# A change to a kernel

A Trainium2 kernel in raw Bass. Each change is traced through the code before it is run; then its result is given, and at the end why.

## The inputs

From the reference program:

~~~python
kernel_name = 'mk_adaln_ffn_d4_seqx_r8_6ba9fa'
~~~

The reference program's inputs, by name, type and shape:

~~~text
x: float32 [64, 32, 128]
cond_8: float32 [64, 8]
L0_cond_weight: float32 [8, 128, 128]
L0_cond_mask: float32 [128, 128]
L0_cond_bias: float32 [128]
L0_ffn_Wg: float32 [8, 128]
L0_ffn_ln_scale: float32 [8, 128]
L0_ffn_ln_bias: float32 [8, 128]
L0_ffn_W1: float32 [8, 128, 32]
L0_ffn_b1: float32 [8, 32]
L0_ffn_W2: float32 [8, 32, 128]
L0_ffn_b2: float32 [8, 128]
L1_cond_skill_gate: float32 [8, 128, 512]
L1_cond_skill_up: float32 [8, 128, 512]
L1_cond_skill_down: float32 [8, 512, 128]
L1_cond_shared_gate: float32 [128, 512]
L1_cond_shared_up: float32 [128, 512]
L1_cond_shared_down: float32 [512, 128]
L1_ffn_gate_w: float32 [128, 32]
L1_ffn_shared_gate_w: float32 [128, 256]
L1_ffn_shared_up_w: float32 [128, 256]
L1_ffn_shared_down_w: float32 [256, 128]
L1_ffn_routed_gate_w: float32 [32, 128, 256]
L1_ffn_routed_up_w: float32 [32, 128, 256]
L1_ffn_routed_down_w: float32 [32, 256, 128]
L2_cond_W_base: float32 [128, 128]
L2_cond_b_base: float32 [128]
L2_cond_As: float32 [8, 16, 128]
L2_cond_Bs: float32 [8, 128, 16]
L2_ffn_weight: float32 [128, 128]
L2_ffn_ln_gamma: float32 [128]
L2_ffn_ln_beta: float32 [128]
L3_cond_W_up: float32 [8, 256, 128]
L3_cond_b_up: float32 [8, 256]
L3_cond_W_gate: float32 [8, 256, 128]
L3_cond_b_gate: float32 [8, 256]
L3_cond_W_down: float32 [8, 128, 256]
L3_cond_b_down: float32 [8, 128]
L3_ffn_k0: bool [256, 512]
L3_ffn_k1: bool [512, 512]
L3_ffn_k2: bool [512, 128]
L3_ffn_s0: float32 []
L3_ffn_s1: float32 []
L3_ffn_s2: float32 []
~~~

## The kernel

This version passes the check below. Parts that the changes do not touch are left out, as marked.

~~~python
from contextlib import ExitStack
import numpy as np
import concourse.bass as bass
from concourse import mybir
F32 = mybir.dt.float32
F32R = mybir.dt.float32r
BF16 = mybir.dt.bfloat16
I32 = mybir.dt.int32
U8 = mybir.dt.uint8
ALU = mybir.AluOpType
ENGINE = mybir.EngineType
ACT = mybir.ActivationFunctionType
AX_X = mybir.AxisListType.X
P = 128
NSEQ, SEQ = 64, 32
NTOK = NSEQ * SEQ
NT = NTOK // P
SPT = P // SEQ
CH = 512
NC = NTOK // CH
TPC = CH // P
E = 8
H0 = 32
I1 = 512
EF, IF = 32, 256
I3 = 256
R2 = 16
# ... lines 28 to 32 left out
GF = NT + EF - 1
# ... lines 34 to 40 left out
B1, BF = I1 // P, IF // P
EARLY = NC // 2
UNIT_G1 = NC * B1
UNIT_FS = UNIT_G1 + G1
UNIT_FR = UNIT_FS + EARLY * BF
UNIT_FT = UNIT_FR + GF
# ... lines 47 to 93 left out
        self.sem, self.n = sem, 0
# ... lines 95 to 105 left out
def at_least(e, sem, value):
    if value > 0:
        e.wait_ge(sem, value)
def bc(ap, n):
    return ap.unsqueeze(2).broadcast_to([ap.shape[0], ap.shape[1], n])
def bm(ap, m):
    return ap.unsqueeze(1).broadcast_to([ap.shape[0], m, ap.shape[1]])
def split(ap, m):
    return ap.rearrange("p (m n) -> p m n", m=m)
# ... lines 115 to 118 left out
def block(b):
    return slice(b * P, (b + 1) * P)
def chunk(c):
    return slice(c * CH, (c + 1) * CH)
def run(chain):
    for _ in chain:
# ... lines 125 to 133 left out
    core = Core()
    core.nc, core.ctx, core.A, core.out = nc, ctx, A, out
    core.where32, core.where16 = where32, where16
    core.S = Signals(nc, ctx)
    memory(core)
    return core
def memory(core):
# ... lines 141 to 146 left out
    def put(name, shape, dt=F32, at=top):
        tensor = nc.alloc_sbuf_tensor_at(name, shape, dt, offset=at[0])
        at[0] += -(-int(np.prod(shape[1:])) * size_of[dt] // 32) * 32
        return tensor
    core.cst = put("cst", [P, sum(n for _, n in core.where32.values())])
    core.csb = put("csb", [P, sum(n for _, n in core.where16.values())], BF16)
    core.xT = put("xT", [P, NTOK])
    core.mixT = put("mixT", [P, NTOK + 2 * P])
    core.small = put("small", [P, 2048])
    core.scratch = put("scratch", [P, 1088])
    core.ints = put("ints", [P, 1024], I32)
    core.hotb1 = put("hotb1", [P, E], BF16)
    core.hotb3 = put("hotb3", [P, E], BF16)
    core.at1 = put("at1", [P, SPT * G1], BF16)
    core.at3 = put("at3", [P, SPT * G3], BF16)
    core.xg = put("xg", [P, RINGX, P])
    core.gated = put("gated", [P, 2, I1])
    core.hid = put("hid", [P, 3, I1])
    core.compared = put("compared", [P, NT * EF])
    core.hotF = put("hotF", [P, NT * EF], BF16)
    core.upto = put("upto", [P, (2 + EF) * NT], BF16)
    core.shared1 = put("shared1", [P, W1C])
    core.sharedF = put("sharedF", [P, W1F])
# ... lines 170 to 176 stand in the diff
    core.s3 = put("s3", [P, 3])
    core.w3 = put("w3", [P, RING3, W3C])
    ring, feed = top[0], top[0] + RING1 * W1C * 4
    core.w1 = put("w1", [P, RING1, W1C])
    core.wf = put("wf", [P, RINGF, W1F], at=[ring])
    core.bhi = put("bhi", [P, 2, 4 * CH], F32R, at=[ring])
    core.blo = put("blo", [P, 2, 4 * CH], F32R, at=[ring + 8 * CH * 4])
    assert max(16 * CH * 4, RINGF * W1F * 4) <= RING1 * W1C * 4
    at = [feed]
    core.l0w = put("l0w", [P, (E + 1) * P], at=at)
    core.maskT = core.l0w[:, E * P:]
    core.cond_all = put("cond_all", [P, E * NSEQ], at=at)
    core.scaled = put("scaled", [P, 2, E, CH], at=at)
    core.l0p = put("l0p", [P, L0P], at=at)
    core.w10, core.w20 = core.l0p[:, 0:E * H0], split(core.l0p[:, E * H0:E * H0 + 2 * P], 2)
    core.lnsT, core.wg0, core.b10, core.l0b = (core.l0p[:, L0P - b:L0P - a] for a, b in (
        (E + 3, 3 * E + 3), (3, E + 3), (1, 3), (0, 1)))
    core.b10s = put("b10s", [P, 2], at=at)
    core.w10s = put("w10s", [P, E * H0], at=at)
    core.w10b = put("w10b", [P, E * H0], at=at)
    core.b20 = put("b20", [E, 3 * P], at=at)
    core.b20p = put("b20p", [E, 3 * P], BF16, at=at)
    core.oh0 = put("oh0", [P, NT * E], BF16, at=at)
    core.ohT = put("ohT", [E, NTOK], BF16, at=at)
    core.gated0 = put("gated0", [P, 2, CH], at=at)
    core.h0 = put("h0", [P, 2, 2, CH], at=at)
    core.yT = put("yT", [P, NTOK], at=at)
    core.xhat = put("xhat", [P, NT, P], at=at)
    assert at[0] <= end, (at[0], end)
    at = [feed]
    core.mix_rows = put("mix_rows", [P, NT, P], at=at)
    core.sorted_rows = put("sorted_rows", [P, NT, P], at=at)
    core.sortedT = put("sortedT", [P, NTOK], at=at)
    core.routed = put("routed", [P, NTOK], at=at)
    there = [at[0]]
    core.lanes_hot = put("lanes_hot", [P, NT, P], BF16, at=there)
    core.tiles_hot = put("tiles_hot", [P, NT, 2 * NT], BF16, at=there)
    core.rows2 = put("rows2", [P, NT, P], at=at)
    assert there[0] <= at[0]
    core.xn = put("xn", [P, NTOK], at=at)
# ... lines 217 to 222 stand in the diff
    assert at[0] <= end, (at[0], end)
    at = [feed]
    core.ahi = put("ahi", [P, 2, 4 * CH], F32R, at=at)
    core.alo = put("alo", [P, 2, 4 * CH], F32R, at=at)
    core.uhi = put("uhi", [P, NTOK], F32R, at=at)
    core.ulo = put("ulo", [P, NTOK], F32R, at=at)
    core.uT = core.mixT
    core.x_out = split(core.mixT[:, 0:NTOK], NT)
    core.bank = [core.ctx.enter_context(nc.psum_tensor(f"bank{i}", [P, CH], F32)) for i in range(8)]
    core.small_at = core.ints_at = 0
    def dram(name, n):
        return nc.dram_tensor(name, [n, P], F32).ap()
    core.mix_dram = dram("mix_dram", NTOK)
    core.routed_dram = dram("routed_dram", NTOK)
    small_tiles(core)
def c32(core, name, rows=P):
    at, n = core.where32[name]
    return core.cst[0:rows, at:at + n]
def c16(core, name, rows=P):
    at, n = core.where16[name]
    return core.csb[0:rows, at:at + n]
def some(core, n):
    core.small_at += n
    assert core.small_at <= core.small.shape[1], core.small_at
    return core.small[:, core.small_at - n:core.small_at]
# ... lines 248 to 252 left out
def small_tiles(core):
    core.cond2, core.condT, core.gate_w, core.halves = some(core, E), some(core, NSEQ), some(core, EF), some(core, NT)
    core.minus1, core.ex, core.warm = some(core, 1), some(core, E), some(core, 1)
    core.wpair, core.hpair, core.hfirst = some(core, 1), some(core, E), some(core, E)
    core.wones, core.atf = core.scratch[:, 0:P], core.scratch[:, P:P + SPT * G1]
    core.route1, core.route3 = Core(), Core()
    for r, groups in ((core.route1, G1), (core.route3, G3)):
# ... lines 260 to 262 left out
        r.upto, r.place = some(core, E), some(core, 1)
        r.src, r.dst, r.first = some_ints(core, SPT * groups), some_ints(core, SPT * groups), some_ints(core, groups)
    core.scale1 = some(core, SPT * G1)
    core.var = [some(core, TPC) for _ in range(2 * NC)]
    core.rstd = [some(core, TPC) for _ in range(2 * NC)]
    core.stats0, core.best0, core.stats2 = some(core, 6 * NT), some(core, NT), some(core, 6 * NT)
# ... lines 269 to 275 stand in the diff
    core.last_scale = some(core, 1)
def entries(core, engine, table, first, n, most):
    return core.nc.values_load_multi_w_load_instructions(
        table[0:1, first:first + n], engines=(engine,), min_val=0, max_val=most,
# ... lines 280 to 288 left out
def sync_program(core, e):
    A, S = core.A, core.S
    e.dma_start(core.xT[:, chunk(0)], A["xT"][:, chunk(0)]).then_inc(S["got_xT0"], 16)
    e.dma_start(core.cond_all[:, :], A["cond_all"].partition_broadcast(P)).then_inc(S["got_cond_all"], 16)
    e.dma_start(core.cond2[0:NSEQ, :], A["cond"]).then_inc(S["got_cond"], 16)
    e.dma_start(core.cond2[NSEQ:P, :], A["cond"]).then_inc(S["got_cond"], 16)
    e.dma_start(core.xT[:, chunk(2)], A["xT"][:, chunk(2)]).then_inc(S["got_xT2"], 16)
# ... lines 296 to 302 stand in the diff
    e.dma_start(core.sharedF[:, :], A["w1f"][0]).then_inc(S["got_sharedF"], 16)
    e.wait_ge(S["route_first"], 1)
    for g in range(G1):
        if g >= RING1:
            e.wait_ge(S["down"], UNIT_G1 + g - RING1 + 1)
        row, = entries(core, ENGINE.SP, core.route1.first, g, 1, E * P)
        e.dma_start(core.w1[:, g % RING1, :], rows_of(A["w1c"])[bass.ds(row, P), :]).then_inc(S[f"got_w1_{g % RING1}"], 16)
        if g == RING1:
            e.wait_ge(S["x1"], NC)
            for name, at, n in (("k0", 0, 2 * F3), ("k1", 2 * F3, 4 * F3), ("k2", 6 * F3, 4 * P)):
                e.dma_start(core.kraw[:, at:at + n], A[name]).then_inc(S["got_k"], 16)
# ... lines 314 to 316 left out
    for c in range(NC):
        e.wait_ge(S["mix_rows"], c + 1)
        e.dma_start(tiles_of(core.mix_dram[c * CH:(c + 1) * CH]), core.mix_rows[:, c * TPC:(c + 1) * TPC, :]).then_inc(S["kept_mix"], 16)
    e.wait_ge(S["firstF"], 1)
    e.wait_ge(S["down"], UNIT_FS)
    for p in range(GF):
# ... lines 323 to 327 left out
        e.dma_start(core.wf[:, p % RINGF, :], rows_of(A["w1f"])[bass.ds(row, P), :]).then_inc(pair_ring(core, p)[0], 16)
    e.wait_ge(S["unsorted"], 16 * NT)
    e.wait_ge(S["sourceF"], 1)
    for c in range(NC):
        e.dma_start(core.rows2[:, c * TPC:(c + 1) * TPC, :], tiles_of(core.routed_dram[c * CH:(c + 1) * CH])).then_inc(S[f"back_{c}"], 16)
# ... lines 333 to 335 left out
    for c in range(NC):
        e.wait_ge(S["turned4"], c + 1)
        e.dma_start(tiles_of(core.out)[:, c * TPC:(c + 1) * TPC, :], core.x_out[:, c * TPC:(c + 1) * TPC, :]).then_inc(S["stored"], 16)
    e.wait_ge(S["stored"], 16 * NC)
def sync_third(core, e, i):
    row, = entries(core, ENGINE.SP, core.route3.first, i, 1, (E - 1) * P)
    e.dma_start(core.w3[:, i % RING3, :], rows_of(core.A["w3c"])[bass.ds(row, P), :]).then_inc(core.S[f"got_w3_{i % RING3}"], 16)
def gpsimd_program(core, e):
    S = core.S
    e.memset(core.halves, -0.5).then_inc(S["halves"], 1)
    e.wait_ge(S["got_l0p"], 16)
    e.tensor_tensor(split(core.w10s[:, :], E), split(core.w10, E), bc(core.lnsT[:, 0:E], H0), ALU.mult).then_inc(S["w10s"], 1)
    e.tensor_tensor(split(core.w10b[:, :], E), split(core.w10, E), bc(core.lnsT[:, E:2 * E], H0), ALU.mult).then_inc(S["w10b"], 1)
# ... lines 349 to 357 left out
    e.memset(core.routed[:, :], 0.0).then_inc(S["routed_zero"], 1)
# ... lines 359 to 364 left out
    for t in range(NT):
        e.wait_ge(S["sink"], SINK_FR + t + EF)
        e.indirect_dma_start(core.routed_dram, bass.IndirectOffsetOnAxis(core.sourceF[:, t:t + 1], 0),
                             core.routed[:, block(t)], None).then_inc(S["unsorted"], 16)
# ... lines 369 to 375 left out
def gpsimd_power(core, e, n):
    e.wait_ge(core.S["var"], n + 1)
    e.tensor_tensor(core.rstd[n], core.var[n], core.halves[:, 0:TPC], ALU.pow).then_inc(core.S["rstd"], 1)
def gpsimd_columns(core, e, r, g):
    for s, at in enumerate(entries(core, ENGINE.Pool, r.src, SPT * g, SPT, NTOK - SEQ)):
        made = e.tensor_copy(core.xg[:, g % RINGX, s * SEQ:(s + 1) * SEQ], core.xT[:, bass.ds(at, SEQ)])
# ... lines 382 to 390 left out
def transposes(core, e, k, of):
    for t in range(TPC):
        last = e.transpose(core.bank[k][:, block(t)], of(t), c32(core, "ident"))
    return last
def tensor_maps(core, e):
    S, bank = core.S, core.bank
# ... lines 397 to 409 left out
def tensor_routing(core, e):
    S, b = core.S, core.bank[7]
    for _ in range(13):
        yield
    for nth, r in ((1, core.route1), (2, core.route3)):
        W = SPT * r.groups
# ... lines 416 to 424 left out
        e.matmul(b[:, E:2 * E], c16(core, "ones"), r.hotb[:, :], start=True, stop=True).then_inc(S["route_ranks"], 1)
# ... lines 426 to 429 left out
        made = e.matmul(b[0:1, 160:160 + W], c16(core, "ones")[:, 0:1], r.at[:, :], start=True, stop=True)
# ... lines 431 to 441 left out
    e.matmul(b[:, NSEQ:NSEQ + 1], c32(core, "ones"), core.absw, start=True, stop=True).then_inc(S["prepared2"], 1)
def tensor_layer0(core, e, c):
    S, bank = core.S, core.bank
    i = c % 2
    b0, b1, b2, b3 = (4 * i + k for k in range(4))
# ... lines 447 to 460 left out
        made = e.matmul(bank[b2][:, t * E:(t + 1) * E], core.yT[:, tile[t]], core.wg0, start=True, stop=True)
    made.then_inc(S["logits0"], 1)
    at_least(e, S["x1"], c - 1)
    transposes(core, e, b1, lambda t: core.yT[:, tile[t]]).then_inc(S["y_turned"], 1)
# ... lines 465 to 472 left out
        made = e.transpose(half[:, block(t)], core.oh0[:, j * E:(j + 1) * E], c16(core, "ident"))
# ... lines 474 to 479 left out
    transposes(core, e, b3, lambda t: core.xhat[:, c * TPC + t, :]).then_inc(S["xhat_turned"], 1)
    yield
    for h, k, k2 in ((0, b0, b2), (1, b3, b1)):
# ... lines 483 to 490 left out
        e.matmul(bank[k][:, :], core.w10s[:, block(h)], core.yT[:, chunk(c)], start=True, stop=True).then_inc(S["up0"], 1)
# ... lines 492 to 497 left out
    to = bank[b1][:, :]
# ... lines 499 to 501 left out
        made = e.matmul(to, core.b20p[:, block(n)], core.ohT[:, chunk(c)], start=False, stop=n == 2)
    made.then_inc(S["out0"], 1)
def tensor_first(core, e, n, w, width, xT, wide):
    S, bank = core.S, core.bank
# ... lines 506 to 513 left out
        made = e.matmul(bank[u][:, at + b * P:at + (b + 1) * P], w[:, width + b * P:width + (b + 1) * P], xT, start=True, stop=True)
    made.then_inc(S["gu"], 1)
def tensor_first_shared(core, e, n, w, b, width, xT):
    S, bank = core.S, core.bank
    e.matmul(bank[n % 2][:, :], w[:, block(b)], xT, start=True, stop=True)
    e.matmul(bank[2 + n % 2][:, :], w[:, width + b * P:width + (b + 1) * P], xT, start=True, stop=True).then_inc(S["gu"], 1)
def tensor_mixture1(core, e):
    S, bank = core.S, core.bank
# ... lines 522 to 537 left out
    def second_products(n):
        e.wait_ge(S["hid"], n + 1)
# ... lines 540 to 565 left out
def tensor_ffn1(core, e):
    S, bank = core.S, core.bank
    def shared_first(n, c, b):
        e.wait_ge(S["hid"], n - 1)
# ... lines 570 to 572 left out
    def shared_second(n, s, b):
        if b == 0:
            e.wait_ge(S["sink"], s - 1)
        e.wait_ge(S["hid"], n + 1)
        e.matmul(bank[4 + s % 2][:, :], core.sharedF[:, 2 * IF + b * P:2 * IF + (b + 1) * P], core.hid[:, n % 3, :],
                 start=b == 0, stop=b == BF - 1).then_inc(S["down"], 1)
    core.tensor_shared_first, core.tensor_shared_second = shared_first, shared_second
# ... lines 580 to 584 left out
    def turn_mixture(c):
        if c == 0:
            e.wait_ge(S["prepared2_read"], 1)
        at_least(e, S["mix_rows"], c)
        transposes(core, e, 7, lambda t: core.mixT[:, block(c * TPC + t)]).then_inc(S["mix_turned"], 1)
    e.wait_ge(S["sink"], SINK_FS)
    for j in range(NT):
        made = e.matmul(split(bank[6][:, :], EF)[:, :, j], core.mixT[:, block(j)], core.gate_w, start=True, stop=True)
    made.then_inc(S["logitsF"], 1)
    first_products(0)
    turn_mixture(0)
    first_products(1)
    e.wait_ge(S["uptoF"], 1)
    for k in range(3):
        e.matmul(bank[5][0:EF, k:k + 1], split(core.upto[:, (2 - k) * NT:(2 - k + EF) * NT], EF)[:, :, NT - 1],
                 c16(core, "ones")[:, 0:1], start=True, stop=True)
    e.matmul(bank[6][:, :], c16(core, "not_before"), core.hotF[:, :], start=True, stop=False)
# ... lines 602 to 609 stand in the diff
            e.wait_ge(S["lanes_hot"], 1 + j // (NT // 2))
        made = e.matmul(bank[6][:, 0:2 * NT], core.lanes_hot[:, j, :], core.tiles_hot[:, j, :], start=j == 0, stop=j == NT - 1)
    made.then_inc(S["sourced"], 1)
    e.wait_ge(S["ofpair"], 1)
    for k in range(3):
        made = e.matmul(bank[5][:, 64 * (k + 1):64 * (k + 1) + GF], core.ofpair[:, block(k - 1)] if k else c32(core, "ones", EF),
# ... lines 616 to 622 left out
    def turn(t):
# ... lines 624 to 629 left out
        e.transpose(bank[6 + t % 2][:, 0:P], core.sorted_rows[:, t, :], c32(core, "ident")).then_inc(S["sorted_turned"], 1)
    def first_pair(p):
        n = UNIT_FR + p
        got, earlier = pair_ring(core, p)
        e.wait_ge(got, 16 * (earlier + p // RINGF + 1))
        e.wait_ge(S["hid"], n - 1 if p < 2 else n - 3)
# ... lines 636 to 638 left out
    def second_pair(p):
        n, s = UNIT_FR + p, SINK_FR + p
        e.wait_ge(S["sink"], s - 1)
        e.wait_ge(S["hid"], n + 1)
        for b in range(BF):
            made = e.matmul(bank[4 + s % 2][:, 0:P], core.hid[:, n % 3, block(b)], core.wf[:, p % RINGF, 2 * IF + b * P:2 * IF + (b + 1) * P],
                            start=b == 0, stop=b == BF - 1)
        made.then_inc(S["down"], 1)
    turn(0)
    turn(1)
    for p in range(GF + 2):
        if p + 2 < NT:
            turn(p + 2)
        if p < GF:
# ... lines 653 to 659 stand in the diff
        core.tensor_shared_first(UNIT_FT + m, EARLY + m // BF, m % BF)
    def second_products(m):
        core.tensor_shared_second(UNIT_FT + m, SINK_FT + m // BF, m % BF)
    def turn_back(c):
# ... lines 664 to 682 stand in the diff
        for t in range(TPC):
# ... lines 684 to 719 stand in the diff
        e.wait_ge(S["clipped"], c + 1)
        e.matmul(bank[c][:, :], core.wq[:, :], core.xn[:, chunk(c)], start=True, stop=True).then_inc(S["quantised"], 1)
def tensor_mixture3(core, e):
    S, bank = core.S, core.bank
    def first_products(i):
# ... lines 725 to 727 left out
        e.wait_ge(S["hid"], n - 3)
# ... lines 729 to 731 left out
    def second_products(i):
        n = UNIT_G3 + i
        at_least(e, S[f"sink3_{i % 2}"], i // 2 - 1)
        e.wait_ge(S["hid"], n + 1)
# ... lines 736 to 760 left out
def tensor_ffn3(core, e):
    S, bank = core.S, core.bank
    for what, c, f in ffn3_order():
# ... lines 764 to 772 left out
        if what == "turn":
            e.wait_ge(S["x4"], c + 1)
            transposes(core, e, 6 + c % 2, lambda t: core.xT[:, block(c * TPC + t)]).then_inc(S["x4_turned"], 1)
# ... lines 776 to 792 left out
def scalar_program(core, e):
    A, S = core.A, core.S
    e.dma_start(core.l0w[:, :], A["l0w"]).then_inc(S["got_l0w"], 16)
    e.dma_start(core.l0p[:, :], A["l0p"]).then_inc(S["got_l0p"], 16)
    e.dma_start(core.xT[:, chunk(1)], A["xT"][:, chunk(1)]).then_inc(S["got_xT1"], 16)
    e.dma_start(core.xT[:, chunk(3)], A["xT"][:, chunk(3)]).then_inc(S["got_xT3"], 16)
    e.dma_start(core.b20[:, 0:P], A["b20"]).then_inc(S["got_b20"], 16)
    e.dma_start(core.csb[:, :], A["csb"]).then_inc(S["got_csb"], 16)
    e.dma_start(core.condT[0:E, :], A["condT"]).then_inc(S["got_kept"], 16)
    e.dma_start(core.gate_w, A["gate_w"]).then_inc(S["got_kept"], 16)
# ... lines 803 to 809 left out
def scalar_maps(core, e):
    S = core.S
    for c in range(NC):
        for _ in range(E // 2 - 1):
# ... lines 814 to 817 left out
        e.activation(core.yT[:, chunk(c)], core.bank[4 * (c % 2)][:, :], ACT.Identity, bias=core.l0b[:, 0:1],
                     scale=1.0).then_inc(S["yT"], 1)
        yield
def scalar_routing(core, e):
    S = core.S
    for _ in range(10):
# ... lines 824 to 826 left out
    e.activation(core.ex, core.cond2, ACT.Exp, bias=core.minus1, scale=1.0).then_inc(S["ex"], 1)
def scalar_layer0(core, e, c):
    S, bank = core.S, core.bank
    i = c % 2
    b0, b1, b2, b3 = (4 * i + k for k in range(4))
# ... lines 832 to 834 left out
    e.activation(core.ohT[:, chunk(c)], bank[b2][0:E, 0:CH // 2].bitcast(BF16), ACT.Copy).then_inc(S["ohT"], 1)
    e.wait_ge(S["xhat_turned"], c + 1)
    e.activation(core.yT[:, chunk(c)], bank[b3][:, :], ACT.Copy).then_inc(S["xh_turned"], 1)
    yield
    for h, k in ((0, b0 if c < 3 else b3), (1, b3)):
# ... lines 840 to 845 left out
        e.activation(core.gated0[:, h, :], bank[k][:, :], ACT.Gelu, bias=core.b10s[:, h:h + 1], scale=1.0).then_inc(S["gelu0"], 1)
    yield
def scalar_gate(core, e, n, width, func, k):
    S = core.S
    at_least(e, S["hid"], n - 1)
    e.wait_ge(S["gu"], n + 1)
    e.activation(core.gated[:, n % 2, 0:width], core.bank[k][:, 0:width], func).then_inc(S["gated"], 1)
def scalar_mixture1(core, e):
    for n in range(UNIT_FS):
        scalar_gate(core, e, n, CH, ACT.Gelu_apprx_tanh, n % 2)
        yield
def scalar_ffn1(core, e):
    S, bank = core.S, core.bank
    def rows_of_mixture(c):
        e.wait_ge(S["mix_turned"], c + 1)
        if c == 0:
            e.wait_ge(S["score"], 1)
        for t in range(TPC):
# ... lines 864 to 877 stand in the diff
    tile(0)
    tile(1)
    for p in range(GF):
        if p + 2 < NT:
            tile(p + 2)
        scalar_gate(core, e, UNIT_FR + p, IF, ACT.Silu, (UNIT_FR + p) % 4)
def scalar_layer2(core, e):
# ... lines 885 to 900 stand in the diff
        n = UNIT_G3 + i
        e.wait_ge(S["hid"], n - 1)
        e.wait_ge(S["gu"], n + 1)
        for b in range(I3 // P):
            made = e.activation(core.gated[:, n % 2, block(b)], bank[n % 4][:, block(b)], ACT.Silu,
                                bias=core.w3[:, i % RING3, 3 * I3 + b:3 * I3 + b + 1], scale=1.0)
        made.then_inc(S["gated"], 1)
    def sink(i):
# ... lines 909 to 911 left out
        at = entries(core, ENGINE.Activation, core.route3.dst, SPT * i, SPT, NTOK + 2 * P - SEQ)
        e.wait_ge(S["down"], n + 1)
        at_least(e, S["sink3_0"], i // 2)
        for q in range(SPT):
            made = e.activation(core.uT[:, bass.ds(at[q], SEQ)], bank[4 + i % 4][:, q * SEQ:(q + 1) * SEQ], ACT.Identity,
                                bias=core.w3[:, i % RING3, W3C - 1:W3C], scale=1.0)
# ... lines 918 to 923 left out
def scalar_ffn3(core, e):
    S, bank = core.S, core.bank
    def high_half(c):
# ... lines 927 to 929 left out
        e.activation(core.uhi[:, chunk(c)], core.uT[:, chunk(c)], ACT.Copy).then_inc(S["u_high"], 1)
    high_half(0)
    for what, c, f in ffn3_order():
# ... lines 933 to 936 left out
        if what == "turn":
            e.wait_ge(S["x4_turned"], c + 1)
            e.activation(core.x_out[:, c * TPC:(c + 1) * TPC, :], split(bank[6 + c % 2][:, :], TPC), ACT.Copy).then_inc(S["turned4"], 1)
# ... lines 940 to 942 left out
        if what == "first":
            if c >= 2:
                e.wait_ge(S["made3"], PLACE3["second", c - 2, 3])
            e.activation(core.ahi[:, c % 2, chunk(f)], bank[n % 6][:, :], ACT.Relu).then_inc(S["high3"], 1)
        else:
            if c >= 2:
                e.wait_ge(S["third3"], c - 1)
            e.activation(core.bhi[:, c % 2, chunk(f)], bank[n % 6][:, :], ACT.Relu).then_inc(S["high3"], 1)
def vector_program(core, e):
    step = Steps(core.S["vector_steps"])
# ... lines 953 to 959 left out
def first_max(core, e, step, logits, m, n, best, tmp, hot, done=None):
# ... lines 961 to 973 left out
    made = e.tensor_tensor(hot, tmp, bc(top, n), ALU.is_equal)
# ... lines 975 to 979 left out
def mean_var(core, e, step, stats, n, index, eps):
    v = stats.rearrange("p (j k) -> p k j", k=6)
    total, apart, minus = (some(core, n) for _ in range(3))
    var = core.var[index]
    a = step(e.tensor_tensor(total, v[:, 1, :], v[:, 4, :], ALU.add))
    b = step(e.tensor_tensor(apart, v[:, 1, :], v[:, 4, :], ALU.subtract))
    c = step(e.tensor_tensor(var, v[:, 2, :], v[:, 5, :], ALU.add))
    e.wait_ge(step.sem, a)
    step(e.tensor_scalar(minus, total, -0.5, None, ALU.mult))
    e.wait_ge(step.sem, b)
    b = step(e.tensor_tensor(apart, apart, apart, ALU.mult))
    e.wait_ge(step.sem, c)
    c = step(e.tensor_scalar(var, var, 1.0 / P, eps, ALU.mult, ALU.add))
# ... lines 993 to 998 stand in the diff
    e.wait_ge(step.sem, s)
    s = step(e.tensor_tensor(rest[:, 0:n], x, parts[:, 0:n], ALU.subtract))
    e.wait_ge(step.sem, s)
    s = step(e.tensor_copy(parts[:, n:2 * n], rest[:, 0:n]))
    e.wait_ge(step.sem, s)
    s = step(e.tensor_tensor(rest[:, n:2 * n], rest[:, 0:n], parts[:, n:2 * n], ALU.subtract))
    e.wait_ge(step.sem, s)
    e.tensor_copy(parts[:, 2 * n:3 * n], rest[:, n:2 * n]).then_inc(done, 1)
def vector_scalings(core, e):
    S, nseq = core.S, CH // SEQ
    for c in range(NC):
        for g in range(E):
# ... lines 1011 to 1020 left out
            e.tensor_tensor(split(core.scaled[:, c % 2, g, :], nseq), split(core.xT[:, chunk(c)], nseq),
                            bc(core.cond_all[:, g * NSEQ + c * nseq:g * NSEQ + (c + 1) * nseq], SEQ), ALU.mult).then_inc(S["scaled"], 1)
# ... lines 1023 to 1025 left out
    S, cond = core.S, core.cond2
# ... lines 1027 to 1046 left out
    t1, t2, w, scaled, both = some(core, E), some(core, E), some(core, 2), some(core, 2), some(core, 1)
# ... lines 1048 to 1074 left out
def vector_route(core, e, step, nth, r):
    S, groups, b = core.S, r.groups, core.bank[7]
    W = SPT * groups
# ... lines 1078 to 1082 left out
    pair, high, to = (core.scratch[0:1, 624 + k * SPT * G1:624 + k * SPT * G1 + W] for k in range(3))
# ... lines 1084 to 1091 left out
    s = step(e.tensor_tensor_scan(r.upto, c32(core, "ones")[:, 0:E], ngroups, 0.0, ALU.mult, ALU.add))
# ... lines 1093 to 1105 left out
        step(e.tensor_scalar(core.wones, c32(core, "ones"), core.wpair, None, ALU.mult))
# ... lines 1107 to 1110 left out
    e.tensor_scalar(r.at[:, :], c32(core, "place")[:, 0:W], r.place, None, ALU.is_equal).then_inc(S["route_at"], 1)
# ... lines 1112 to 1129 left out
    e.tensor_scalar(r.src[0:1, :], high, float(SEQ), None, ALU.mult).then_inc(S["route_src"], 1)
# ... lines 1131 to 1133 left out
    e.tensor_tensor(to, to, b[0:1, 160:160 + W], ALU.mult).then_inc(S["route_read"], 1)
    e.wait_ge(S["route_read"], nth)
    e.tensor_tensor(r.dst[0:1, :], to, spill, ALU.add).then_inc(S["route_dst"], 1)
# ... lines 1137 to 1140 left out
    for _ in range(6):
# ... lines 1142 to 1144 left out
def vector_prepare2(core, e, step):
    S, b = core.S, core.bank[7]
    inv = some(core, 1)
    e.wait_ge(S["got_w2"], 16 * 6)
    e.tensor_reduce(core.absw, core.wraw[:, :], AX_X, ALU.add, apply_absolute_value=True).then_inc(S["absw"], 1)
# ... lines 1150 to 1157 left out
    s = step(e.reciprocal(inv, inv))
    yield
    e.wait_ge(step.sem, s)
    s = step(e.tensor_scalar(core.wq[:, :], core.wraw[:, :], inv, MAGIC, ALU.mult, ALU.add))
    e.wait_ge(step.sem, s)
# ... lines 1163 to 1168 stand in the diff
    b0, b1, b2, b3 = (4 * i + k for k in range(4))
    tiles = range(c * TPC, (c + 1) * TPC)
    if c == 0:
        e.wait_ge(S["b10_shift"], 1)
        e.wait_ge(S["got_l0p"], 16)
# ... lines 1174 to 1177 left out
    for t in range(TPC):
        s = step(e.bn_stats(core.stats0[:, 6 * tiles[t]:6 * tiles[t] + 6], bank[b1][:, block(t)]))
    e.wait_ge(step.sem, s)
    minus = mean_var(core, e, step, core.stats0[:, 6 * c * TPC:6 * (c + 1) * TPC], TPC, c, 1e-5)
# ... lines 1182 to 1184 left out
    e.wait_ge(S["rstd"], c + 1)
    for t in range(TPC):
        made = e.tensor_scalar(core.xhat[:, tiles[t], :], bank[b1][:, block(t)], minus[:, t:t + 1], core.rstd[c][:, t:t + 1],
                               ALU.add, ALU.mult)
# ... lines 1189 to 1201 left out
    e.tensor_tensor(core.xT[:, chunk(c)], core.xT[:, chunk(c)], bank[b1][:, :], ALU.add).then_inc(S["x1"], 1)
def vector_hidden(core, e, n, width, up):
    S = core.S
    at_least(e, S["down"], n - 2)
    e.wait_ge(S["gated"], n + 1)
    e.tensor_tensor(core.hid[:, n % 3, 0:width], core.gated[:, n % 2, 0:width], up, ALU.mult).then_inc(S["hid"], 1)
def vector_mixture1(core, e, step):
    S, bank, r = core.S, core.bank, core.route1
    def sink_chunk(c):
        e.wait_ge(S["down"], B1 * (c + 1))
        e.tensor_copy(core.mixT[:, chunk(c)], bank[4 + c % 2][:, :]).then_inc(S["sink"], 1)
    def sink_group(g):
# ... lines 1214 to 1219 left out
        for q in range(SPT):
            slot = SPT * g + q
            to = core.mixT[:, bass.ds(at[q], SEQ)]
# ... lines 1223 to 1233 left out
def vector_ffn1(core, e, step):
    S, bank = core.S, core.bank
# ... lines 1236 to 1238 left out
    def sink_chunk(n, s, c):
        e.wait_ge(S["down"], n + 1)
        e.tensor_tensor(core.xT[:, chunk(c)], core.xT[:, chunk(c)], bank[4 + s % 2][:, :], ALU.add).then_inc(S["sink"], 1)
    core.vector_hidden, core.vector_sink_chunk = hidden, sink_chunk
# ... lines 1243 to 1245 left out
    e.tensor_reduce(core.bestF, logits.rearrange("p e j -> p j e"), AX_X, ALU.max).then_inc(S["bestF"], 1)
# ... lines 1247 to 1275 left out
    for h in range(2):
        e.tensor_tensor(core.lanes_hot[:, h * HT:(h + 1) * HT, :], bm(c32(core, "iota_mid"), HT),
                        bc(place[:, h * HT:(h + 1) * HT], P), ALU.is_equal).then_inc(S["lanes_hot"], 1)
    columns, of_expert, pair = some(core, 3)[0:EF, :], some(core, 2)[0:EF, :], some(core, 1)[0:EF, :]
# ... lines 1280 to 1285 left out
        step(e.tensor_scalar(core.ofpair[:, block(k)], c32(core, "ones", EF), of_expert[:, 1 - k:2 - k], None, ALU.mult))
# ... lines 1287 to 1291 left out
    e.tensor_scalar(core.begunF, c32(core, "group", EF)[:, 0:GF], pair, None, ALU.is_ge).then_inc(S["ofpair"], 1)
# ... lines 1293 to 1312 left out
    def sink_pair(p):
# ... lines 1314 to 1318 left out
        to = core.routed[:, bass.ds(at, P)]
        e.wait_ge(S["down"], n + 1)
        e.wait_ge(S["sink"], s)
        e.scalar_tensor_tensor(to, bank[4 + s % 2][:, 0:P], core.maskF[:, p:p + 1], to, ALU.mult, ALU.add).then_inc(S["sink"], 1)
    for p in range(GF + 2):
        if p < GF:
            n = UNIT_FR + p
            vector_hidden(core, e, n, IF, bank[n % 4][:, IF:2 * IF])
        if 0 <= p - 2 < GF:
# ... lines 1328 to 1334 stand in the diff
        core.vector_sink_chunk(UNIT_FT + BF * m + BF - 1, SINK_FT + m, EARLY + m)
    def routed(c):
        e.wait_ge(S["back_turned"], c + 1)
        e.wait_ge(S["sink"], SINK_FS + c + 1 if c < EARLY else SINK_FT + c - EARLY + 1)
        e.tensor_tensor(core.xT[:, chunk(c)], core.xT[:, chunk(c)], bank[BANKS2[c][0]][:, :], ALU.add).then_inc(S["x2"], 1)
    def lowered(c):
        if c == 0:
            e.wait_ge(S["prepared2_read"], 1)
        e.wait_ge(S["lowered"], c + 1)
        e.tensor_tensor(split(core.hsT[:, c, :], nseq), split(bank[BANKS2[c][1]][:, :], nseq),
                        bc(core.wx[:, c * nseq:(c + 1) * nseq], SEQ), ALU.mult).then_inc(S["hsT"], 1)
    def spread(c):
        e.wait_ge(S["adapted"], c + 1)
        for t in range(TPC):
# ... lines 1349 to 1358 stand in the diff
    hidden(0)
    hidden(1)
# ... lines 1361 to 1386 stand in the diff
    e.tensor_reduce(core.top2, peak, AX_X, ALU.max).then_inc(S["top2"], 1)
    e.wait_ge(S["top_turned"], 1)
    e.tensor_reduce(core.top_row[0:1, :], bank[6][0:1, 0:P], AX_X, ALU.max).then_inc(S["top_row"], 1)
    e.wait_ge(S["top_spread"], 1)
# ... lines 1391 to 1394 left out
    def clipped(c):
        part = core.xn[:, chunk(c)]
        e.tensor_scalar(part, part, core.most, core.least, ALU.min, ALU.max).then_inc(S["clipped"], 1)
    def added(c):
        e.wait_ge(S["quantised"], c + 1)
        e.scalar_tensor_tensor(core.xT[:, chunk(c)], bank[c][:, :], core.beta, core.xT[:, chunk(c)], ALU.mult, ALU.add).then_inc(S["x3"], 1)
# ... lines 1401 to 1405 left out
def vector_signs(core, e, step):
    S, kf, s3 = core.S, core.kf, core.s3
    sign, twice, minus, size = (some(core, 2) for _ in range(4))
# ... lines 1409 to 1434 left out
def vector_mixture3(core, e, step):
    S, bank = core.S, core.bank
    def hidden(i):
# ... lines 1438 to 1444 left out
        made.then_inc(S["hid"], 1)
# ... lines 1446 to 1459 left out
def vector_ffn3(core, e):
    S, bank = core.S, core.bank
    def low_half(c):
        e.wait_ge(S["u_high"], c + 1)
        e.tensor_tensor(core.ulo[:, chunk(c)], core.uT[:, chunk(c)], core.uhi[:, chunk(c)].bitcast(F32),
                        ALU.subtract).then_inc(S["u_low"], 1)
    low_half(0)
    for what, c, f in ffn3_order():
# ... lines 1468 to 1479 left out
        e.scalar_tensor_tensor(low[:, c % 2, chunk(f)], bank[n % 6][:, :], 0.0, high[:, c % 2, chunk(f)].bitcast(F32),
                               ALU.max, ALU.subtract).then_inc(S["evicted3"], 1)
def build(nc, A, out, where32, where16):
    with ExitStack() as ctx:
        core = start(nc, ctx, A, out, where32, where16)
# ... lines 1485 to 1490 left out
def laid_out(x):
    def get(n):
        return np.asarray(x[n])
    def side(blocks):
        a = blocks.reshape(*blocks.shape[:-2], -1, P, blocks.shape[-1])
        return np.moveaxis(a, -3, -2).reshape(*blocks.shape[:-2], P, -1)
    def turned(a):
        return np.swapaxes(a, -1, -2)
    (cst, where32), (csb, where16) = constants()
    tokens = get("x").reshape(NTOK, P)
    cond = get("cond_8")
    arrays = {
        "cst": cst, "csb": csb, "xT": tokens.T, "cond": cond, "condT": cond.T,
        "cond_all": cond.T.reshape(E * NSEQ),
        "l0w": np.concatenate([get("L0_cond_weight").transpose(2, 0, 1).reshape(P, E * P), get("L0_cond_mask").T], 1),
        "l0p": np.concatenate([get("L0_ffn_W1").transpose(1, 0, 2).reshape(P, E * H0), side(get("L0_ffn_W2").reshape(E * H0, P)),
                               get("L0_ffn_ln_scale").T, get("L0_ffn_ln_bias").T, get("L0_ffn_Wg").T,
                               get("L0_ffn_b1").reshape(2, P).T, get("L0_cond_bias").reshape(P, 1)], 1),
# ... lines 1509 to 1515 stand in the diff
                               side(np.concatenate([get("L1_cond_shared_down")[None], get("L1_cond_skill_down")]))
                               for n in ("gate", "up", "down")], 2),
        "w1f": np.concatenate([np.concatenate([get(f"L1_ffn_shared_{n}_w")[None], get(f"L1_ffn_routed_{n}_w")])
                               if n != "down" else
                               side(np.concatenate([get("L1_ffn_shared_down_w")[None], get("L1_ffn_routed_down_w")]))
                               for n in ("gate", "up", "down")], 2),
        "w3c": np.concatenate([turned(get("L3_cond_W_up")), turned(get("L3_cond_W_gate")),
                               side(turned(get("L3_cond_W_down"))),
                               *(turned(get("L3_cond_b_" + n).reshape(E, -1, P)) for n in ("up", "gate", "down"))], 2),
    }
    for i in range(3):
        arrays[f"k{i}"] = side(get(f"L3_ffn_k{i}"))
        arrays[f"s{i}"] = get(f"L3_ffn_s{i}").reshape(1)
    return {n: np.ascontiguousarray(a) for n, a in arrays.items()}, where32, where16
def kernel(**inputs):
# ... lines 1531 to 1534 left out
    A = {n: nc.dram_tensor(f"in_{n}", a.shape, mybir.dt.from_np(a.dtype), kind="ExternalInput").ap()
# ... lines 1536 to 1540 left out
~~~

## The check

Each version is built for the chip and then run in the instruction-level simulator with its race detector on. The run must end, and the outputs must be finite and agree with the reference within bounds. A version can fail by a data race, a semaphore race, a deadlock, NaN or inf, wrong values, a read of memory that it has not written, or a refusal by the build. The simulator fills memory that was never written with NaN and refuses most reads of bytes that still belong to an earlier tile.

## Change 1, to the kernel above

~~~diff
--- before.py
+++ after.py
@@ -170,7 +170,9 @@
     core.adaT = put("adaT", [P, P])
     core.wbT = put("wbT", [P, P])
     core.adbT = put("adbT", [P, P])
-    core.bb2 = put("bb2", [1, P])
+    core.bb2 = put("bb2", [3, 3 * P])
+    core.bb2p = put("bb2p", [3, 3 * P], BF16)
+    core.bb2r = put("bb2r", [3, P], BF16)
     core.lng2 = put("lng2", [P, 2])
     core.wraw = put("wraw", [P, P])
     core.wq = put("wq", [P, P])
@@ -217,6 +219,7 @@
     core.hsT = put("hsT", [P, NC, CH], at=at)
     core.kraw = put("kraw", [P, 2 * F3 + 4 * F3 + 4 * P], U8, at=at)
     core.kf = put("kf", [P, 2 * F3], at=at)
+    core.diag = split(core.kf[:, :], 2)
     core.w3a = put("w3a", [P, F3], F32R, at=at)
     core.w3b = put("w3b", [P, 4 * F3], F32R, at=at)
     core.w3d = put("w3d", [P, 4 * P], F32R, at=at)
@@ -269,7 +272,6 @@
     core.bestF, core.score = some(core, NT), some(core, NT)
     core.sourceF, core.firstF, core.tileF = some_ints(core, NT), some_ints(core, GF), some_ints(core, GF)
     core.ofpair, core.begunF = some(core, 2 * P)[0:EF, :], some(core, GF)[0:EF, :]
-    core.scaled2 = [some(core, TPC) for _ in range(NC)]
     core.maskF = some(core, GF)
     core.absw, core.wx, core.top2, core.top_row = some(core, 1), some(core, NSEQ), some(core, 1), some(core, 1)
     core.beta, core.most, core.least = some(core, 1), some(core, 1), some(core, 1)
@@ -296,7 +298,7 @@
     e.dma_start(core.cst[:, :], A["cst"]).then_inc(S["got_cst"], 16)
     e.dma_start(core.shared1[:, :], A["w1c"][0]).then_inc(S["got_shared1"], 16)
     for to, of in ((core.adaT[:, :], A["adaT"]), (core.wbT[:, :], A["wbT"]), (core.adbT[:, :], A["adbT"]),
-                   (core.bb2[:, :], A["bb2"]), (core.lng2[:, :], A["lng2"]), (core.wraw[:, :], A["wraw"])):
+                   (core.bb2[:, 0:P], A["bb2"].partition_broadcast(3)), (core.lng2[:, :], A["lng2"]), (core.wraw[:, :], A["wraw"])):
         e.dma_start(to, of).then_inc(S["got_w2"], 16)
     for i in range(3):
         e.dma_start(core.s3[:, i:i + 1], A[f"s{i}"].partition_broadcast(P)).then_inc(S["got_s3"], 16)
@@ -602,8 +604,8 @@
     e.matmul(bank[6][:, :], c16(core, "ones"), core.upto[:, 2 * NT:], start=False, stop=True).then_inc(S["rankedF"], 1)
     turn_mixture(1)
     second_products(0)
+    turn_mixture(2)
     first_products(2)
-    turn_mixture(2)
     turn_mixture(3)
     for j in range(NT):
         if j % (NT // 2) == 0:
@@ -653,7 +655,7 @@
             first_pair(p)
         if 0 <= p - 2 < GF:
             second_pair(p - 2)
-BANKS2 = ((6, 7), (0, 1), (2, 3), (4, 5))
+BANKS2 = ((6, 7), (1, 3), (0, 2), (4, 5))
 def tensor_layer2(core, e):
     S, bank = core.S, core.bank
     def first_products(m):
@@ -664,19 +666,21 @@
         if c == 0:
             e.wait_ge(S["sortedT"], NT)
         elif c == 1:
-            e.wait_ge(S["hid"], UNIT_FT + (NC - EARLY) * BF)
-        elif c == 3:
+            e.wait_ge(S["hid"], UNIT_FT + 3)
+        elif c == 2:
+            e.wait_ge(S["hid"], UNIT_FT + 4)
+        else:
             e.wait_ge(S["sink"], SINK_FT + NC - EARLY)
         e.wait_ge(S[f"back_{c}"], 16)
         transposes(core, e, BANKS2[c][0], lambda t: core.rows2[:, c * TPC + t, :]).then_inc(S["back_turned"], 1)
     def lower(c):
-        if c == 0:
-            e.wait_ge(S["got_w2"], 16 * 6)
         e.wait_ge(S["x2"], c + 1)
         e.matmul(bank[BANKS2[c][1]][:, :], core.adaT[:, :], core.xT[:, chunk(c)], start=True, stop=True).then_inc(S["lowered"], 1)
     def adapt(c):
         to = bank[BANKS2[c][0]]
-        e.matmul(split(to[:, :], TPC), c32(core, "ones")[0:1, :], bm(core.bb2[:, :], TPC), start=True, stop=False)
+        if c == 0:
+            e.wait_ge(S["centred"], 1)
+        e.matmul(split(to[:, :], TPC), c16(core, "ones")[0:3, :], bm(core.bb2r[:, :], TPC), start=True, stop=False)
         for t in range(TPC):
             e.matmul(to[:, block(t)], core.xT[:, block(c * TPC + t)], core.wbT[:, :], start=False, stop=False)
         e.wait_ge(S["hsT"], c + 1)
@@ -684,36 +688,48 @@
             made = e.matmul(to[:, block(t)], core.hsT[:, c, block(t)], core.adbT[:, :], start=False, stop=t == TPC - 1)
         made.then_inc(S["adapted"], 1)
     def turn_normed(c):
-        e.wait_ge(S["normed"], c + 1)
-        transposes(core, e, BANKS2[c][1], lambda t: core.rows2[:, c * TPC + t, :]).then_inc(S["norm_turned"], 1)
+        e.wait_ge(S["rows2"], c + 1)
+        e.wait_ge(S["diag"], c + 1)
+        for t in range(TPC):
+            made = e.matmul(bank[BANKS2[c][1]][:, block(t)], core.rows2[:, c * TPC + t, :], core.diag[:, c % 2, block(t)],
+                            start=True, stop=True)
+        made.then_inc(S["norm_turned"], 1)
+    def keep_clock(n):
+        for _ in range(n):
+            e.matmul(bank[7][:, :], c16(core, "ones"), core.csb[:, 0:CH], start=True, stop=True)
     first_products(0)
     first_products(1)
     second_products(0)
     first_products(2)
     second_products(1)
     turn_back(0)
+    turn_back(1)
     first_products(3)
     lower(0)
+    lower(1)
     second_products(2)
     adapt(0)
-    turn_back(1)
     second_products(3)
-    lower(1)
     turn_back(2)
     adapt(1)
-    turn_normed(0)
     lower(2)
     turn_back(3)
+    turn_normed(0)
     adapt(2)
+    lower(3)
     turn_normed(1)
-    lower(3)
     adapt(3)
     turn_normed(2)
+    e.wait_ge(S["xnT"], 1)
+    keep_clock(8)
     turn_normed(3)
+    keep_clock(7)
     e.wait_ge(S["top2"], 1)
     e.transpose(bank[6][0:1, 0:P], core.top2, c32(core, "ident")).then_inc(S["top_turned"], 1)
+    keep_clock(2)
     e.wait_ge(S["top_row"], 1)
     e.matmul(bank[6][:, 0:1], c32(core, "ones")[0:1, :], core.top_row[0:1, :], start=True, stop=True).then_inc(S["top_spread"], 1)
+    keep_clock(3)
     for c in range(NC):
         if c == 0:
             e.wait_ge(S["wq"], 1)
@@ -864,14 +880,21 @@
             j = c * TPC + t
             made = e.activation(core.mix_rows[:, j, :], bank[7][:, block(t)], ACT.Copy, scale=core.score[:, j:j + 1])
         made.then_inc(S["mix_rows"], 1)
-    e.activation(core.warm, c32(core, "ones")[:, 0:1], ACT.Sigmoid)
+    e.activation(core.warm, c32(core, "ones")[:, 0:1], ACT.Sigmoid).then_inc(S["warm"], 1)
     e.wait_ge(S["bestF"], 1)
     e.activation(core.score, core.bestF, ACT.Sigmoid).then_inc(S["score"], 1)
-    scalar_gate(core, e, UNIT_FS, CH, ACT.Silu, UNIT_FS % 2)
+    e.wait_ge(S["warm"], 1)
+    e.activation(core.warm, c32(core, "ones")[:, 0:1], ACT.Silu)
+    def gate(m):
+        scalar_gate(core, e, UNIT_FS + m, CH, ACT.Silu, (UNIT_FS + m) % 2)
+    gate(0)
     rows_of_mixture(0)
-    for m in range(1, EARLY * BF):
-        scalar_gate(core, e, UNIT_FS + m, CH, ACT.Silu, (UNIT_FS + m) % 2)
-        rows_of_mixture(m)
+    gate(1)
+    rows_of_mixture(1)
+    rows_of_mixture(2)
+    gate(2)
+    rows_of_mixture(3)
+    gate(3)
     def tile(t):
         e.wait_ge(S["sorted_turned"], t + 1)
         e.activation(core.sortedT[:, block(t)], bank[6 + t % 2][:, 0:P], ACT.Copy).then_inc(S["sortedT"], 1)
@@ -885,16 +908,21 @@
     S, bank = core.S, core.bank
     for n in range(UNIT_FT, UNIT_G3):
         scalar_gate(core, e, n, CH, ACT.Silu, n % 2)
-    for c in range(NC):
-        b0, b1 = BANKS2[c]
-        e.wait_ge(S["scaled2"], c + 1)
-        for t in range(TPC):
-            made = e.activation(core.rows2[:, c * TPC + t, :], bank[b0][:, block(t)], ACT.Identity,
-                                bias=core.scaled2[c][:, t:t + 1], scale=core.rstd[NC + c][:, t:t + 1])
-        made.then_inc(S["normed"], 1)
+    def rows(c):
+        e.wait_ge(S["adapted"], c + 1)
+        e.activation(core.rows2[:, c * TPC:(c + 1) * TPC, :], split(bank[BANKS2[c][0]][:, :], TPC), ACT.Copy).then_inc(S["rows2"], 1)
+    def columns(c):
         e.wait_ge(S["norm_turned"], c + 1)
-        e.activation(core.xn[:, chunk(c)], bank[b1][:, :], ACT.Identity, bias=core.lng2[:, 1:2],
+        e.activation(core.xn[:, chunk(c)], bank[BANKS2[c][1]][:, :], ACT.Identity, bias=core.lng2[:, 1:2],
                      scale=core.lng2[:, 0:1]).then_inc(S["xnT"], 1)
+    rows(0)
+    rows(1)
+    columns(0)
+    rows(2)
+    columns(1)
+    rows(3)
+    columns(2)
+    columns(3)
 def scalar_mixture3(core, e):
     S, bank = core.S, core.bank
     def gate(i):
@@ -993,6 +1021,17 @@
     e.wait_ge(step.sem, c)
     e.scalar_tensor_tensor(var, apart, 0.25, var, ALU.mult, ALU.add).then_inc(core.S["var"], 1)
     return minus
+def variance(core, e, step, stats, n, index, eps):
+    v = stats.rearrange("p (j k) -> p k j", k=6)
+    apart, var = some(core, n), core.var[index]
+    b = step(e.tensor_tensor(apart, v[:, 1, :], v[:, 4, :], ALU.subtract))
+    c = step(e.tensor_tensor(var, v[:, 2, :], v[:, 5, :], ALU.add))
+    e.wait_ge(step.sem, b)
+    b = step(e.tensor_tensor(apart, apart, apart, ALU.mult))
+    e.wait_ge(step.sem, c)
+    c = step(e.tensor_scalar(var, var, 1.0 / P, eps, ALU.mult, ALU.add))
+    e.wait_ge(step.sem, c)
+    e.scalar_tensor_tensor(var, apart, 0.25, var, ALU.mult, ALU.add).then_inc(core.S["var"], 1)
 def bf16_parts(e, step, x, parts, rest, done):
     n = x.shape[-1]
     s = step(e.tensor_copy(parts[:, 0:n], x))
@@ -1163,6 +1202,25 @@
     s = step(e.tensor_scalar(core.wq[:, :], core.wq[:, :], MAGIC, -1.0, ALU.subtract, ALU.max))
     e.wait_ge(step.sem, s)
     e.tensor_scalar(core.wq[:, :], core.wq[:, :], 1.0, None, ALU.min).then_inc(S["wq"], 1)
+    yield
+    for w in (core.wbT[:, :], core.adbT[:, :], core.bb2[:, 0:P]):
+        mean = some(core, 1)[0:w.shape[0], :]
+        s = step(e.tensor_reduce(mean, w, AX_X, ALU.add))
+        e.wait_ge(step.sem, s)
+        s = step(e.tensor_scalar(mean, mean, -1.0 / P, None, ALU.mult))
+        e.wait_ge(step.sem, s)
+        s = step(e.tensor_scalar(w, w, mean, None, ALU.add))
+        yield
+    e.wait_ge(step.sem, s)
+    bf16_parts(e, step, core.bb2[:, 0:P], core.bb2p, core.bb2[:, P:3 * P], S["bb2p"])
+    yield
+    e.wait_ge(S["bb2p"], 1)
+    mine = [c32(core, "ident", 3)[:, k:k + 1] for k in range(3)]
+    s = step(e.tensor_scalar(core.bb2r[:, :], core.bb2p[:, 0:P], mine[0], None, ALU.mult))
+    e.wait_ge(step.sem, s)
+    s = step(e.scalar_tensor_tensor(core.bb2r[:, :], core.bb2p[:, P:2 * P], mine[1], core.bb2r[:, :], ALU.mult, ALU.add))
+    e.wait_ge(step.sem, s)
+    e.scalar_tensor_tensor(core.bb2r[:, :], core.bb2p[:, 2 * P:3 * P], mine[2], core.bb2r[:, :], ALU.mult, ALU.add).then_inc(S["centred"], 1)
 def vector_layer0(core, e, step, c):
     S, bank = core.S, core.bank
     i = c % 2
@@ -1328,7 +1386,7 @@
             sink_pair(p - 2)
 def vector_layer2(core, e, step):
     S, bank = core.S, core.bank
-    peak, nseq, minus = some(core, NC), CH // SEQ, {}
+    peak, nseq = some(core, NC), CH // SEQ
     def hidden(m):
         core.vector_hidden(UNIT_FT + m)
     def sink_chunk(m):
@@ -1349,10 +1407,12 @@
             j = c * TPC + t
             s = step(e.bn_stats(core.stats2[:, 6 * j:6 * j + 6], bank[BANKS2[c][0]][:, block(t)]))
         e.wait_ge(step.sem, s)
-        minus[c] = mean_var(core, e, step, core.stats2[:, 6 * c * TPC:6 * (c + 1) * TPC], TPC, NC + c, 1e-3)
-    def shift(c):
+        variance(core, e, step, core.stats2[:, 6 * c * TPC:6 * (c + 1) * TPC], TPC, NC + c, 1e-3)
+    def diagonals(c):
         e.wait_ge(S["rstd"], NC + c + 1)
-        e.tensor_tensor(core.scaled2[c], minus[c], core.rstd[NC + c], ALU.mult).then_inc(S["scaled2"], 1)
+        at_least(e, S["norm_turned"], c - 1)
+        e.tensor_tensor(split(core.diag[:, c % 2, :], TPC), bm(c32(core, "ident"), TPC), bc(core.rstd[NC + c], P),
+                        ALU.mult).then_inc(S["diag"], 1)
     def highest(c):
         e.wait_ge(S["xnT"], c + 1)
         step(e.tensor_reduce(peak[:, c:c + 1], core.xn[:, chunk(c)], AX_X, ALU.max, apply_absolute_value=True))
@@ -1361,26 +1421,26 @@
     hidden(2)
     sink_chunk(0)
     routed(0)
+    routed(1)
     hidden(3)
     lowered(0)
-    routed(1)
+    lowered(1)
     spread(0)
     sink_chunk(1)
-    lowered(1)
     routed(2)
-    shift(0)
+    diagonals(0)
     spread(1)
     lowered(2)
     routed(3)
-    shift(1)
-    highest(0)
+    diagonals(1)
     spread(2)
     lowered(3)
-    shift(2)
+    highest(0)
+    diagonals(2)
     highest(1)
     spread(3)
-    shift(3)
     highest(2)
+    diagonals(3)
     highest(3)
     gmax = some(core, 1)
     e.wait_ge(step.sem, step.n)
@@ -1509,7 +1569,7 @@
         "b20": get("L0_ffn_b2"),
         "gate_w": get("L1_ffn_gate_w"),
         "adaT": get("L2_cond_As").reshape(E * R2, P).T, "wbT": get("L2_cond_W_base").T,
-        "adbT": get("L2_cond_Bs").transpose(0, 2, 1).reshape(E * R2, P), "bb2": get("L2_cond_b_base").reshape(1, P),
+        "adbT": get("L2_cond_Bs").transpose(0, 2, 1).reshape(E * R2, P), "bb2": get("L2_cond_b_base"),
         "lng2": np.stack([get("L2_ffn_ln_gamma"), get("L2_ffn_ln_beta")], 1), "wraw": get("L2_ffn_weight"),
         "w1c": np.concatenate([np.concatenate([get("L1_cond_shared_" + n)[None], get("L1_cond_skill_" + n)])
                                if n != "down" else
~~~

### Trace

1. Hunks in order.
   - memory: `bb2` grows to [3, 384] F32. `bb2p` [3, 384] and `bb2r` [3, 128] BF16 are new. `diag` is a view of `kf`.
   - small_tiles: `scaled2` goes.
   - sync: `bb2[:, 0:P]` is loaded by partition_broadcast(3).
   - tensor_ffn1: `turn_mixture(2)` moves before `first_products(2)`.
   - BANKS2: chunk 1 takes banks (1,3), chunk 2 takes (0,2).
   - tensor_layer2: new waits in `turn_back`, no got_w2 wait in `lower`, a bf16 bias matmul, diagonal matmuls, `keep_clock` on bank 7, a new order.
   - scalar_ffn1: a `warm` semaphore and a new gate/rows order.
   - scalar_layer2: `rows` and `columns`.
   - vector: `variance`, centring in prepare2, `diagonals`, a new order.
   - host: `bb2` becomes one-dimensional.

2. Space. Per partition `bb2` goes from 512 to 1536 bytes, `bb2p` takes 768 and `bb2r` 256, a growth of 2048. The total needs left-out lines, so no sum is formed. In `small`, `scaled2` frees 16 columns and `variance` drops `total` and `minus`, 8 columns a chunk, against 3 for the means. `small` shrinks.

3. Bias load. `A["bb2"].partition_broadcast(3)` fills partitions 0..2, the same form as `cond_all`. got_w2 still counts six DMAs, and `e.wait_ge(S["got_w2"], 16 * 6)` on VectorE precedes the centring.

4. Who orders PE's read of `adaT` now that `lower(0)` has no got_w2 wait? `lower` waits x2, which VectorE raises in `routed`. VectorE passed got_w2 in prepare2, and PE's `turn_mixture(0)` waits `prepared2_read`, downstream of it. The chain holds.

5. Centring. Each `mean` is reduced, waited on, scaled, waited on, then used as a pointer scalar. Every write goes through the step counter, so the later wait for `s` also covers the `wbT` and `adbT` writes. `bf16_parts` writes `bb2p` 0:384 and uses `bb2[:, 128:384]` as rest, and its last copy raises `bb2p`, which is waited on. The three products with identity columns leave part p on partition p of `bb2r`. The last raises `centred`, and `adapt(0)` waits it before reading `bb2r`, `wbT` or `adbT`. The added yields need the generator to be run out; its driver is left out.

6. Bias matmul. Stationary `c16("ones")[0:3, :]` is [3,128] and moving `bm(bb2r, 4)` is [3,4,128], both bf16 from partition 0. The output is one bank, 512 columns, start=True. The fp32 products then accumulate. Summing three parts rebuilds the bias.

7. Does dropping the mean change values? The free dimension of `wbT` and `adbT` is the output feature, so centring each row makes every adapted token row sum to zero. `variance` keeps the between-half term. With lhsT = rows2 [token, feature] and rhs = diag, out[feature, token] = rows2[token, feature]·rstd[token]. The formula agrees with the old normalisation.

8. `diag` size. `kf` is [P, 2*F3], and `chunk(f)` over `ahi` of 4*CH suggests F3 = 512, so each slot holds four 128-column blocks. For c = 2, `at_least(norm_turned, 1)` protects slot 0; for c = 3, 2 protects slot 1. The definition of `vector_signs`, which writes `kf`, is printed after that of layer 2. Its call site is left out.

9. Banks in layer 2. Does `turn_back(1)`, issued before `first_products(3)`, lose bank 1 to unit 3? Unit n uses n%2 and 2+n%2. UNIT_FT = 16 + G1 + 4 + 47. G1 is left out; packing 64 sequences for 8 experts in fours needs at most (64 + 24)/4 = 22, giving 89. Then units 0 and 2 use banks 1,3 and units 1 and 3 use 0,2. The waits fit exactly: hid UNIT_FT+3 frees 1,3 and UNIT_FT+4 frees 0,2. Banks 4,5 wait for both sinks. An even UNIT_FT would break this, but the new waits are shaped for an odd one.

10. Order by hand.
   - VectorE does hidden 0–2, sink 0, routed 0–1, hidden 3. `turn_back(1)` needs hid UNIT_FT+3, raised before `sink_chunk(0)`, which needs down UNIT_FT+2 from `second_products(1)`, already issued.
   - Middle: `turn_normed(0)` needs rows2 1 and diag 1. VectorE reaches `diagonals(0)` after `routed(2)`, whose `turn_back(2)` is earlier on PE. ScalarE's `rows(1)` needs adapted 2, and `adapt(1)` precedes `turn_normed(0)`.
   - Last: `turn_normed(3)` needs diag 4, after `highest(2)`, which needs xnT 3 through `columns(2)`, after `rows(3)`. That needs adapted 4, issued before `turn_normed(2)`. No cycle.

11. `rows(c)` overwrites rows2 chunk c, last read by PE in `turn_back(c)`. The `adapted` wait comes later on PE, so it closes. `turn_normed(c)` overwrites the bank VectorE read in `lowered(c)`; PE waited hsT c+1 in `adapt(c)`.

12. Reads of the adapted bank. Both `rows(c)` on ScalarE and `bn_stats` in `spread(c)` wait only `adapted` c+1, and both read `BANKS2[c][0]`. Before, ScalarE waited scaled2, after VectorE's statistics; now nothing orders the pair. The Trainium skill's PSUM page says reads of one bank and quadrant by these two engines collide on the chip, reads against reads included. This is a hardware hazard. As a memory race it has no writer: PE rewrites bank 6 only after top2, banks 0 and 1 after `clipped`, and bank 4 after layer 2, all after the two reads. Whether the simulator reports a read-read bank conflict is not shown. It stays the one open hazard.

13. `keep_clock` writes bank 7. Its last reader is `columns(0)`, and `e.wait_ge(S["xnT"], 1)` precedes the first call. Its results are never read. Its moving operand needs at least 512 columns in `csb`, whose width is left out; ident, ones and not_before are among its contents. The transpose into bank 6 follows top2, and `rows(0)` was waited through rows2.

14. ffn1 order. PE issues products 0, turn 0, products 1, turn 1, second 0, turn 2, products 2, turn 3. ScalarE runs gate 0, rows 0, gate 1, rows 1, rows 2, gate 2, rows 3, gate 3. Turn 2 waits mix_rows 2, from rows 1; gate 2 needs products 2, issued after turn 2; turn 3 waits rows 2. No cycle. The second `warm` write waits the first through S["warm"].

15. Weighing. The riskiest new access is the pair of bank reads in step 12. It has no writer and so is not an ordinary data race, but a bank check that counts reads would fail it as B. Behind it come the bank parity, the width of `csb` and the generator's driver, all on unseen lines. Values, orders and reuse close on the printed lines, so the forecast is a narrow pass.

Verdict before the run: it passes the check (chance of passing: 56 in 100).

### Result

The version failed with a data race.

~~~text
PsumBankConflict: PSUM bank conflict (core 0): Activation READ(bank6) and the earlier DVE READ(bank6) both use PSUM bank 6, partitions 0-31, and nothing orders them: the earlier instruction is DVE instruction #608 and engine Activation is only synchronized with DVE instructions through #603.
Prior Instruction I-4584 : DVE BNStats out=[dt.float32@small_53_set+511:[[2048, 128], [1, 6]]] in=[dt.float32@bank6_set+384:[[512, 128], [1, 128]]]  update:S[vector_steps]++1
Current Instruction I-1550 : ACT Activation wait:S[adapted]>=1 out=[dt.float32@rows2_104_set:[[2048, 128], [1, 512]]] in=[dt.float32@bank6_set:[[512, 128], [1, 512]], 0, 1, 0] func=ActivationFunctionType.Copy  update:S[rows2]++1
~~~

## Trying a fix

Step 12 found this fault. `rows(0)` is the current Activation instruction, waiting only `S[adapted]>=1`; BNStats #608, for the fourth block of bank6, is unordered, since Activation knows DVE only through #603. Waiting for chunk c's `var` supplies the order.

~~~diff
--- before.py
+++ after.py
@@ -911,4 +911,5 @@
     def rows(c):
         e.wait_ge(S["adapted"], c + 1)
+        e.wait_ge(S["var"], NC + c + 1)
         e.activation(core.rows2[:, c * TPC:(c + 1) * TPC, :], split(bank[BANKS2[c][0]][:, :], TPC), ACT.Copy).then_inc(S["rows2"], 1)
     def columns(c):
~~~

`variance` follows a wait that covers all four `bn_stats`, and its last instruction raises `var` to NC + c + 1, so `rows(c)` starts after the reads of its bank. `diagonals` waits `rstd` before the next `variance`, which orders the increments. `spread(3)` needs only `columns(1)`, which precedes `rows(3)`, so no cycle appears. What the first fault may hide is the bank parity and unseen uses of `kf`; both look likely sound. Chance of passing: 84 in 100.

The patched version passed the check.

The run confirms that waiting `var` at NC + c + 1 orders the two bank readers; it did not involve a chip. The cure orders more than needed: the Copy also waits for five `variance` instructions, whose overlap it gives up. A signal raised where the statistics end would suffice. "`spread(3)` needs only `columns(1)`" is false: it also waits `adapted` at 4 and follows `diagonals(2)`, though no cycle results. Bank parity and `kf` were guesses at left-out lines.

## Why change 1 failed

The deciding rule is that two engines may not use one PSUM bank and quadrant unordered, reads against reads included. The check enforces it, and the PSUM page of the Trainium skill states it. Before the change, ScalarE waited `scaled2`, which VectorE raised only after the statistics, so the two reads could not meet.

On a chip the pair could give wrong results too, if the two reads overlap in time: that page measured ScalarE-read with VectorE-read on one bank and quadrant raising `PSUM_COLLISION`, with colliding readers mostly getting wrong data. This kernel was not run on one.

The trace in hindsight. Step 12 found the hazard, then set it aside: "As a memory race it has no writer". Step 15 made a pass of that. It forecast a pass on the unsupported chance that the check ignores two reads, although the page cited counts them. The printed waits alone show that nothing orders the two engines, so a failure was the better forecast before the run.

Step 9's bound is also unsupported. Its (64 + 24)/4 = 22 treats 64 sequences with one slot each; the printed code does not state how many experts a sequence takes, though `cond2` loads the 64 rows twice, which hints at two slots each, and `G1` is left out. The parity of UNIT_FT was therefore inferred from the new waits' shape, not derived. The runs settle nothing about it beyond the patched version passing.

To carry over. When a change touches the waits of two engines that use one PSUM bank in the same quadrant, check that each access by one engine is ordered before or after each access by the other; having no writer does not clear the pair. When a wait is replaced, list the order the old one carried.
